# A change to a kernel

A Trainium2 kernel in raw Bass. Each change is traced through the code before it is run; then its result is given, and at the end why.

## The inputs

From the reference program:

~~~python
kernel_name = 'mk_sandwich_d1_jaxref_r4_72d827'
_drawn_inputs = setup_inputs
def setup_inputs(seed: int=0):
    np.random.seed(seed)
    _w = jnp.asarray
    def _L0_attn_setup():
        import jax, jax.numpy as jnp
        import numpy as np
        D_MODEL = 256
        NUM_HEADS = 16
        D_H = D_MODEL // NUM_HEADS
        BATCH, SEQ = (4, 512)
        key = jax.random.key(seed)
        kx, kq, kk, kv, ko = jax.random.split(key, 5)
        sigma = (2.0 / (D_MODEL + D_MODEL)) ** 0.5
        def trunc(k):
            return jax.random.truncated_normal(k, -3.0, 3.0, (D_MODEL, D_MODEL), dtype=jnp.float32) * sigma
        return {'x': jax.random.normal(kx, (BATCH, SEQ, D_MODEL), dtype=jnp.float32), 'Wq': trunc(kq), 'Wk': trunc(kk), 'Wv': trunc(kv), 'Wo': trunc(ko)}
    _L0_attn_in = _L0_attn_setup()
    def _L0_ffn_setup():
        import jax, jax.numpy as jnp
        import numpy as np
        ALPHA = 1.702
        LIMIT = 7.0
        TOP_K = 2
        key = jax.random.key(seed)
        ks = jax.random.split(key, 4)
        B, S, H, E, I = (2, 256, 256, 8, 512)
        return {'hidden_states': jax.random.normal(ks[0], (B, S, H), jnp.float32), 'router_weight': jax.random.normal(ks[1], (E, H), jnp.float32), 'router_bias': jnp.zeros((E,), jnp.float32), 'gate_up_proj': jax.random.normal(ks[2], (E, H, 2 * I), jnp.float32) * 0.02, 'gate_up_bias': jnp.zeros((E, 2 * I), jnp.float32), 'down_proj': jax.random.normal(ks[3], (E, I, H), jnp.float32) * 0.02, 'down_bias': jnp.zeros((E, H), jnp.float32)}
    _L0_ffn_in = _L0_ffn_setup()
    _d = {'L0_attn_x': _L0_attn_in['x'], 'L0_attn_Wq': _L0_attn_in['Wq'], 'L0_attn_Wk': _L0_attn_in['Wk'], 'L0_attn_Wv': _L0_attn_in['Wv'], 'L0_attn_Wo': _L0_attn_in['Wo'], 'L0_ffn_router_weight': _L0_ffn_in['router_weight'], 'L0_ffn_router_bias': _L0_ffn_in['router_bias'], 'L0_ffn_gate_up_proj': _L0_ffn_in['gate_up_proj'], 'L0_ffn_gate_up_bias': _L0_ffn_in['gate_up_bias'], 'L0_ffn_down_proj': _L0_ffn_in['down_proj'], 'L0_ffn_down_bias': _L0_ffn_in['down_bias']}
    _x0 = _d['L0_attn_x']
    _d['L0_attn_x'] = jax.random.normal(jax.random.fold_in(jax.random.key(seed), 1), (8, 1024, 256), dtype=_x0.dtype)
    del _x0
    return _d
def setup_inputs(seed=0):
    import zlib
    import numpy as np
    out = dict(_drawn_inputs(seed))
    spreads = {'L0_ffn_router_bias': (0.0, 0.486),
     'L0_ffn_gate_up_bias': (0.0, 0.1),
     'L0_ffn_down_bias': (0.0, 0.1)}
    factors = {}
    for name, (base, spread) in spreads.items():
        noise = np.random.default_rng([zlib.crc32(name.encode()), seed]).standard_normal(out[name].shape)
        drawn = base * np.exp(spread * noise) if base else spread * noise
        out[name] = jnp.asarray(drawn.astype(out[name].dtype))
    for name, factor in factors.items():
        out[name] = (out[name] * factor).astype(out[name].dtype)
    return out
~~~

## The kernel

This version passes the check below. Parts that the changes do not touch are left out, as marked.

~~~python
from contextlib import ExitStack
import concourse.bass as bass
from concourse import mybir
ALU = mybir.AluOpType
ACT = mybir.ActivationFunctionType
AX = mybir.AxisListType
F32 = mybir.dt.float32
BF16 = mybir.dt.bfloat16
I32 = mybir.dt.int32
U32 = mybir.dt.uint32
P = 128
QUAD = 32
B, S, D = 8, 1024, 256
T = B * S
H, DH = 16, 16
KT = D // P
HALF = 512
NB = HALF // P
SB = S // P
PARTS = 3
E, I = 8, 512
TOPK = 2
# ... lines 23 to 27 left out
MASKED = -1.0e30
ROWS = 6 * DH
ROWS_M = ROWS + 2
ROW = D + 5
REGION = T + P
TILES = T * TOPK // P + E
# ... lines 34 to 36 left out
def opening_stage(nc, const32, const16, c32, c16, gate_up_bias, down_bias, bias_parts, consts_in):
    with ExitStack() as ctx:
        c16_in = ctx.enter_context(nc.sbuf_tensor("c16_in", list(const16.shape), F32))
# ... lines 40 to 46 left out
        def _(sp):
            sp.dma_start(c32[:], const32).then_inc(consts_in, 16)
            sp.dma_start(c16_in[:], const16).then_inc(consts_in, 16)
# ... lines 50 to 55 left out
        def _(dve):
            dve.wait_ge(consts_in, 32)
            dve.tensor_copy(c16[:], c16_in[:]).then_inc(consts_in, 1)
# ... lines 59 to 67 left out
def first_stage(nc, x, wq_t, wk_t, wv_t, qk_parts, v_aug, consts):
    STORES = 4 * PARTS + 1
    STEPS = 2 * B
    ident = consts["ident"]
    with ExitStack() as ctx:
        def sb(name, shape, dt=F32):
            return ctx.enter_context(nc.sbuf_tensor(name, shape, dt))
        def sem(name):
            return ctx.enter_context(nc.semaphore(name))
# ... lines 77 to 85 left out
        xn_t = sb("xn_t", [P, 2, KT, HALF])
        rest = sb("rest", [P, 2, HALF])
        parts = sb("parts", [P, 2, PARTS, 4, HALF], BF16)
        vout = sb("vout", [P, 2, H, NB, 2 * DH])
        ps_t = ctx.enter_context(nc.psum_tensor("ps_t", [P, KT, HALF], F32))
        ps_m = ctx.enter_context(nc.psum_tensor("ps_m", [P, 4, HALF], F32))
# ... lines 92 to 97 left out
        v_ps, v_ready, ones = sem("v_ps"), sem("v_ready"), sem("ones")
        out_done = [sem(f"a_out{u}") for u in range(2)]
        x_t = x.rearrange("b (u c p) d -> b u p c d", u=2, p=P)
        v_t = v_aug.rearrange("(b h) p (u c) d -> b u p h (c d)", b=B, u=2)
        qk_t = qk_parts.rearrange("(b m h) w z d (u t) -> b u z w m h d t", b=B, m=2, u=2)
        block = ctx.enter_context(nc.Block())
        @block.sync
        def _(sp):
            for u in range(2):
                sp.dma_start(xin[:, u], x_t[0, u]).then_inc(x_in[u], 16)
            for j, w in enumerate((wq_t, wk_t)):
# ... lines 109 to 117 left out
            with sp.Fori(0, B - 1) as b:
# ... lines 119 to 127 left out
        def _(dve):
            dve.memset(vout[:], 1.0).then_inc(ones, 1)
# ... lines 130 to 154 left out
            with dve.Fori(0, B - 1) as b:
# ... lines 156 to 160 left out
        def _(act):
            act.wait_ge(ones, 1)
# ... lines 163 to 185 left out
            with act.Fori(0, B - 1) as b:
# ... lines 187 to 194 left out
        def _(pool):
            def root(n):
                pool.wait_ge(mv_ready, n + 1)
                pool.tensor_tensor(var[:], mv[:, :, 1], consts["eps"], ALU.add).then_inc(var_ready, 1)
                pool.wait_ge(var_ready, n + 1)
                pool.tensor_tensor(rstd[:], var[:], consts["power"], ALU.pow).then_inc(rstd_ready, 1)
# ... lines 201 to 209 left out
            with pool.Fori(0, B - 1) as b:
# ... lines 211 to 215 left out
        def _(pe):
# ... lines 217 to 233 left out
                    for k in range(KT):
                        last = pe.matmul(ps_v[:, c], xn_t[:, u, k, c * P:(c + 1) * P], w_v[:, k],
                                         start=(k == 0), stop=(k == KT - 1))
                last.then_inc(v_ps, 1)
            turn_over(0, 0)
            pe.wait_ge(weights_in, 48)
            q_and_k(0, 0)
            turn_over(1, 1)
            v(0, 0)
            with pe.Fori(0, B - 1) as b:
                for u in range(2):
                    n = b * 2 + 1 + u
                    q_and_k(n, 1 - u)
                    turn_over(n + 1, u)
# ... lines 248 to 264 stand in the diff
        def sem(name):
            return ctx.enter_context(nc.semaphore(name))
        qs = sb("qs", [P, SETS * 4, S], BF16)
        ks = sb("ks", [P, SETS * 4, S], BF16)
        vs = sb("vs", [P, SETS * 4, SB, 2 * DH])
        cmax = sb("cmax", [P, 2, NM])
        rmax = sb("rmax", [P, 2, SB])
        mpart = sb("mpart", [P, 2, SB], BF16)
        mrow = sb("mrow", [2 * SB, P], BF16)
# ... lines 274 to 279 stand in the diff
        loads = [sem(f"loads{s}") for s in range(SETS * 4)]
        rows_in = [sem(f"rows_in{s}") for s in range(SETS * 4)]
        ones, carried = sem("b_ones"), sem("b_carried")
        s_scores, s_cmax = sem("s_scores"), sem("s_cmax")
# ... lines 284 to 295 stand in the diff
        block = ctx.enter_context(nc.Block())
        @block.sync
        def _(sp):
            def load(n, slot):
                at = 0
                for z, often in ((0, 3), (1, 2), (2, 1)):
                    rows = slice(at, at + often * DH)
                    sp.dma_start(qs[rows, slot], qk_parts[n, 0, z:z + 1].broadcast_to([often, DH, S])).then_inc(loads[slot], 16)
                    sp.dma_start(ks[rows, slot], qk_parts[n, 1, 0:often]).then_inc(loads[slot], 16)
                    at += often * DH
                sp.dma_start(vs[:, slot], v_aug[n]).then_inc(loads[slot], 16)
            def turn(i, u, refill=True):
                quad = i * SETS + u
                for k in range(2):
                    sp.wait_ge(o_copied[k], quad + 2)
                sp.dma_start(o_t[quad], ot[:]).then_inc(o_out, 16)
                if refill:
                    for d in range(4):
                        load((quad + SETS) * 4 + d, u * 4 + d)
            for n in range(SETS * 4):
                load(n, n)
            with sp.Fori(0, LOOP - 1) as i:
                for u in range(SETS):
                    turn(i, u)
            for quad in range((LOOP - 1) * SETS, QUADS):
                turn(quad // SETS, quad % SETS, refill=quad + SETS < QUADS)
            sp.wait_ge(o_out, (QUADS + 1) * 16)
        @block.gpsimd
        def _(pool):
            def rows(n, slot):
                pool.wait_ge(rows_sb, n + 1)
                pool.wait_ge(carried, n + 1)
                pool.tensor_tensor(pad[:, 1:2], pad[:, 0:1], pad[:, 0:1], ALU.add).then_inc(carried, 1)
                pool.dma_start(qs[ROWS:ROWS_M, slot], mrow[:]).then_inc(rows_in[slot], 16)
            pool.memset(pad[:, 0:1], 0.0).then_inc(carried, 1)
            pool.wait_ge(carried, 1)
            pool.memset(ks[ROWS:ROWS_M], -1.0).then_inc(ones, 1)
            pool.wait_ge(ones, 1)
# ... lines 334 to 352 stand in the diff
                        if left is not None:
                            dve.wait_ge(*left)
# ... lines 355 to 363 stand in the diff
                dve.wait_ge(pv_done, (quad + 1) * NE + RP // 4)
                dve.tensor_copy(ot[:, HALF:S], ps_o[:, HALF:S]).then_inc(o_copied[1], 1)
            def turn(i, u, heads=4, first=False):
                quad = i * SETS + u
                if heads < 1:
                    second_bank_out(quad - 1)
                def last_quad_out(c):
                    if c == second_out and not first:
                        second_bank_out(quad - 1)
                def first_bank_out(c=first_out):
                    if c == first_out:
                        dve.wait_ge(pv_done, quad * NE + first_bank + RP // 4)
                        dve.wait_ge(o_out, quad * 16 + 16)
                        dve.tensor_copy(ot[:, 0:HALF], ps_o[:, 0:HALF]).then_inc(o_copied[0], 1)
# ... lines 378 to 384 stand in the diff
                    dve.wait_ge(rows_ps, HEADS)
                    slot, times = head(i, u, AHEAD + heads - 2)
                    dve.wait_ge(rows_in[slot], (times + 1) * 16)
                    dve.tensor_copy(mrow[:], rows_tile).then_inc(rows_sb, 1)
# ... lines 389 to 395 stand in the diff
                turn(quad // SETS, quad % SETS, heads=max(0, min(4, HEADS - quad * 4 - AHEAD)))
            second_bank_out(QUADS - 1)
        @block.scalar
        def _(act):
            act.preload_act_table(ACT.Exp)
            act.sem_inc(e_done, RE)
            def high(h, par):
                act.wait_ge(s_rmax, h + 1)
                act.activation(mpart[:, 0], rmax[:, par], ACT.Copy).then_inc(s_mhi, 1)
            def turn(i, u, heads=4):
                quad = i * SETS + u
                for c, (j, q0, w) in enumerate(EXPC):
                    act.wait_ge(pv_done, quad * NE + c + 1)
                    for s in range(4):
                        g = c * 4 + s
                        d, m = divmod(g, NM)
                        if m == HIGH_AT and d < (heads + 1 if 0 < heads < 4 else heads):
                            act.wait_ge(rows_ps, quad * 4 + AHEAD - 1 + d)
                            high(quad * 4 + AHEAD - 1 + d, (AHEAD - 1 + d) % 2)
                        act.wait_ge(e_scores, quad * NE * 4 + g + 1)
                        act.activation(pw[:, g % RP, 0:w], ps_e[:, g % RE, 0:w], ACT.Exp, scale=SCALE).then_inc(e_done, 1)
            for h in range(AHEAD - 1):
# ... lines 418 to 420 left out
            for turns in (range(0, E), range(E, LOOP)):
                with act.Fori(turns.start, turns.stop) as i:
                    if turns.start == 0:
                        load_expert(act, i)
                    for u in range(SETS):
                        turn(i, u)
            for quad in range(LOOP * SETS, QUADS):
                turn(quad // SETS, quad % SETS, heads=max(0, min(4, HEADS - quad * 4 - AHEAD)))
        @block.tensor
        def _(pe):
            pe.sem_inc(pv_done, RP // 4)
            def max_scores(h, slot, c, first=False):
                i, k0, w = MAXC[c]
                if not (first and c < RS):
# ... lines 435 to 446 stand in the diff
                    pe.transpose(rows_tile, mpart[:].rearrange("p z i -> p (z i)"), ident_b).then_inc(rows_ps, 1)
            def exp_scores(quad, slot, c, s):
# ... lines 449 to 468 stand in the diff
                        d, m = divmod(c * 4 + s, NM)
                        if d < heads:
                            slot, times = head(i, u, AHEAD + d)
                            if m == 0:
                                pe.wait_ge(loads[slot], (times + 1) * 7 * 16)
                            max_scores(quad * 4 + AHEAD + d, slot, m)
                        elif d == heads and m == TURN_AT and 0 < heads < 4:
                            pe.wait_ge(s_mlo, HEADS)
                            pe.transpose(rows_tile, mpart[:].rearrange("p z i -> p (z i)"), ident_b).then_inc(rows_ps, 1)
                        if c + 1 < NE:
                            exp_scores(quad, u * 4 + s, c + 1, s)
                        elif more:
# ... lines 481 to 489 stand in the diff
                    max_scores(h, h, c, first=(h == 0))
            pe.wait_ge(ones, 1)
# ... lines 492 to 502 stand in the diff
    def on(self, instruction):
        instruction.then_inc(self.sem, 1)
        self.n += 1
    def wait(self, engine):
        engine.wait_ge(self.sem, self.start + self.n)
def output_stage(nc, x, o_t, rden, wo_t, router_t, router_bias, x1, xs, consts, kept, bias_parts, biases, biases_in):
    STEPS = 2 * B
    CHAIN_A, CHAIN_B = 2, 14
    FIRST = 5
    base, table, expert_f = kept
    b_gu, b_dn = biases
    iota_e = consts["iota_e"]
    with ExitStack() as ctx:
        def sb(name, shape, dt=F32):
            return ctx.enter_context(nc.sbuf_tensor(name, shape, dt))
        def sem(name):
            return ctx.enter_context(nc.semaphore(name))
# ... lines 520 to 523 left out
        o_in = sb("o_in", [P, 2, KT, HALF])
        rd_in = sb("rd_in", [P, 2, KT, HALF])
        on = sb("on", [P, KT, HALF])
# ... lines 527 to 531 left out
        h_t = sb("h_t", [P, KT, HALF])
# ... lines 533 to 551 left out
        zeros = sb("zeros", [P, NB, ROW])
        zero_at = sb("zero_at", [P, E], I32)
        count = sb("count", [P, E])
        above = sb("above", [P, E, T // P])
# ... lines 556 to 563 left out
        ps_t = ctx.enter_context(nc.psum_tensor("c_ps_t", [P, KT, HALF], F32))
        ps_r = ctx.enter_context(nc.psum_tensor("ps_r", [P, HALF], F32))
        ps_k = ctx.enter_context(nc.psum_tensor("ps_k", [P, HALF], F32))
# ... lines 567 to 580 left out
        o_v = o_t.rearrange("(b t q) (s z d) (u c) -> b u t z q s d c", b=B, t=KT, s=4, z=2, u=2)
        den_v = o_t.rearrange("q (s r) t -> (q s) r t", s=4)[:, DH]
# ... lines 583 to 589 left out
        def _(sp):
            for k in range(2):
                sp.dma_start(den[:, k * HALF:(k + 1) * HALF], den_v[:, k * HALF:(k + 1) * HALF]).then_inc(den_in[k], 16)
# ... lines 593 to 598 left out
            def load_rden(b, u):
                for t in range(KT):
                    sp.dma_start(rd_in[:, u, t], rd_v[b, u, t].unsqueeze(1).broadcast_to([H // KT, DH, HALF])).then_inc(loads[u], 16)
# ... lines 602 to 609 left out
            for u in range(2):
                sp.wait_ge(rd_ready, u + 1)
                sp.dma_start(rden[:, u * HALF:(u + 1) * HALF], den[:, u * HALF:(u + 1) * HALF]).then_inc(rd_out[u], 16)
# ... lines 613 to 620 left out
            with sp.Fori(0, B - 1) as b:
# ... lines 622 to 629 left out
            for k in range(SPARE // NB):
                sp.dma_start(xs[DUMMY + k * NB * P:DUMMY + (k + 1) * NB * P, :].rearrange("(c p) d -> p c d", p=P),
                             zeros[:]).then_inc(zeros_out, 16)
# ... lines 633 to 635 left out
            for e in range(E):
                row = sp.value_load(zero_at[0:1, e:e + 1], min_val=0, max_val=E * REGION - P)
                sp.dma_start(xs[bass.ds(row, P), :], zeros[:, 0]).then_inc(zeros_out, 16)
# ... lines 639 to 642 left out
        def _(dve):
            dve.memset(sel[:, NB], 0.0)
            for e in range(E):
                last = dve.memset(base[:, e:e + 1], float(e * REGION))
            last.then_inc(base_set, 1)
            dve.memset(zeros[:], 0.0).then_inc(zeroed, 1)
            for u in range(2):
                dve.sem_inc(stored[u], 16)
            for k in range(2):
                dve.wait_ge(den_in[k], 16)
                dve.reciprocal(den[:, k * HALF:(k + 1) * HALF], den[:, k * HALF:(k + 1) * HALF]).then_inc(rd_ready, 1)
            dve.wait_ge(weights_in, 48)
            dve.wait_ge(base_set, 1)
            for u in range(2):
                last = dve.tensor_scalar(h[:, u, :, D + 4], consts["place"], float((u - 2) * TOPK * HALF), None, ALU.add)
# ... lines 658 to 671 left out
            def choose(n, mark):
                dve.wait_ge(r_ps, n + 1)
                mark.on(dve.tensor_tensor(logits[:], ps_rv, bias_r[:].unsqueeze(1).broadcast_to([P, NB, E]), ALU.add))
# ... lines 675 to 692 left out
                dve.tensor_tensor(sel[:, 0:NB], hot[:, :, 0], hot[:, :, 1], ALU.add).then_inc(sel_ready, 1)
            def place(n, u, mark):
                dve.wait_ge(ex_ready, n + 1)
                mark.on(dve.reduce_sum(total[:], ex[:], AX.X))
# ... lines 697 to 702 left out
                mark.on(dve.tensor_scalar(h[:, u, :, D + 4], h[:, u, :, D + 4], float(2 * TOPK * HALF), None, ALU.add))
                dve.wait_ge(k_ps, n + 1)
                mark.on(dve.tensor_tensor(pos[:], ps_kv, base.unsqueeze(1).broadcast_to([P, NB, E]), ALU.add))
                mark.wait(dve)
                mark.on(dve.tensor_tensor(base, base, ps_k[:, NB * E:(NB + 1) * E], ALU.add))
# ... lines 708 to 711 left out
                mark.on(dve.reduce_sum(slot_f[:].rearrange("p c k -> p (c k)"), prod[:].rearrange("p c k e -> p (c k) e"), AX.X))
                mark.wait(dve)
                dve.tensor_copy(slot_i[:, u], slot_f[:].rearrange("p c k -> p (c k)")).then_inc(slots_ready, 1)
            def turn(n, u, ahead=None, before=True):
                a, r = Marks(chain_a, n * CHAIN_A), Marks(chain_b, (n - 1) * CHAIN_B)
                dve.wait_ge(w_ps, n + 1)
                moments(a, lambda c: ps_w[:, u, c], 0)
                dve.wait_ge(mv_ready, n * 2 + 1)
                dve.tensor_scalar(minus[:], mv[:, 0, :, 0], -1.0, None, ALU.mult).then_inc(minus_ready, 1)
                if ahead is not None:
                    normalise(n + 1, ahead, 1 - u)
                dve.wait_ge(centred, n + 1)
                dve.wait_ge(rstd_ready, n * 2 + 1)
                dve.wait_ge(stored[u], (n - u) * 8 + 16)
                dve.wait_ge(x_loads[u], (n - u) * 8 + 16)
                for c in range(NB):
                    last = dve.scalar_tensor_tensor(x1_sb[:, u, c], y[:, c], rstd[:, 0, c:c + 1], xin[:, u, c], ALU.mult, ALU.add)
                last.then_inc(x1_ready, 1)
                dve.wait_ge(x1_ready, n + 1)
                moments(a, lambda c: x1_sb[:, u, c], 1)
                if before:
                    choose(n - 1, r)
                    place(n - 1, 1 - u, r)
                    assert r.n == CHAIN_B, r.n
                dve.wait_ge(h_free, n + 1)
                dve.wait_ge(rstd_ready, n * 2 + 2)
                for c in range(NB):
                    last = dve.tensor_scalar(h[:, u, c, 0:D], x1_sb[:, u, c], mv[:, 1, c, 0:1], rstd[:, 1, c:c + 1], ALU.subtract, ALU.mult)
                last.then_inc(h_ready, 1)
                assert a.n == CHAIN_A, a.n
            normalise(0, 0, 0)
            turn(0, 0, ahead=0, before=False)
            with dve.Fori(0, B - 1) as b:
                turn(b * 2 + 1, 1, ahead=b + 1)
                turn(b * 2 + 2, 0, ahead=b + 1)
            turn(STEPS - 1, 1)
# ... lines 748 to 751 left out
            dve.tensor_copy(zero_at[:], base).then_inc(zero_at_ready, 1)
            mark = Marks(chain_b, STEPS * CHAIN_B)
            mark.on(dve.tensor_tensor(count[:], base, consts["region"], ALU.subtract))
            mark.wait(dve)
            mark.on(dve.tensor_tensor(above[:], count[:].unsqueeze(2).broadcast_to([P, E, T // P]),
                                      consts["tile_at"][:, 0:T // P].unsqueeze(1).broadcast_to([P, E, T // P]), ALU.is_gt))
            mark.wait(dve)
            mark.on(dve.reduce_sum(n_tiles[:], above[:], AX.X))
            mark.wait(dve)
            mark.on(dve.tensor_tensor(upto[:], n_tiles[:].unsqueeze(1).broadcast_to([P, E, E]),
                                      consts["not_after"].rearrange("p (e f) -> p e f", f=E), ALU.mult))
            mark.on(dve.tensor_scalar(step[:], n_tiles[:], -float(P), float(REGION), ALU.mult, ALU.add))
            mark.wait(dve)
            mark.on(dve.reduce_sum(ends[:], upto[:], AX.X))
            mark.wait(dve)
            mark.on(dve.tensor_tensor(past[:], ends[:].unsqueeze(1).broadcast_to([P, ENTRIES, E]),
                                      consts["tile"].unsqueeze(2).broadcast_to([P, ENTRIES, E]), ALU.is_le))
            mark.wait(dve)
            mark.on(dve.tensor_tensor(moved[:], past[:], step[:].unsqueeze(1).broadcast_to([P, ENTRIES, E]), ALU.mult))
            mark.on(dve.reduce_sum(entry[:, 1], past[:], AX.X))
            mark.wait(dve)
            mark.on(dve.reduce_sum(entry[:, 0], moved[:], AX.X))
            mark.wait(dve)
            mark.on(dve.tensor_tensor(table[:, 0], entry[:, 0], consts["tile_at"], ALU.add))
# ... lines 776 to 778 left out
        def _(act):
# ... lines 780 to 783 left out
            def turn(n, u, before=True):
                act.wait_ge(minus_ready, n + 1)
                for c in range(NB):
                    last = act.activation(y[:, c], ps_w[:, u, c], ACT.Identity, bias=minus[:, c:c + 1])
                last.then_inc(centred, 1)
                if before:
                    exponentials(n - 1)
                act.wait_ge(t_ps, n + 1)
                act.activation(h_t[:], ps_t[:], ACT.Copy).then_inc(t_ready, 1)
            turn(0, 0, before=False)
            with act.Fori(0, B - 1) as b:
                turn(b * 2 + 1, 1)
                turn(b * 2 + 2, 0)
            turn(STEPS - 1, 1)
            exponentials(STEPS - 1)
        @block.gpsimd
        def _(pool):
            def root(n, k):
                pool.wait_ge(mv_ready, n * 2 + k + 1)
                pool.tensor_tensor(var[:, k], mv[:, k, :, 1], consts["eps"], ALU.add).then_inc(var_ready, 1)
                pool.wait_ge(var_ready, n * 2 + k + 1)
                pool.tensor_tensor(rstd[:, k], var[:, k], consts["power"], ALU.pow).then_inc(rstd_ready, 1)
            def scatter(n, u, half):
                if half == 0:
                    pool.wait_ge(slots_ready, n + 1)
                    pool.tensor_tensor(pad[:, 4 + u:5 + u], consts["row"], consts["row"], ALU.add)
# ... lines 810 to 812 left out
            def turn(n, u, done=None, before=True):
                root(n, 0)
                if done is not None:
                    scatter(n - 2, u, 1)
                root(n, 1)
                if done is not None:
                    pool.wait_ge(scattered[u], done * NB * TOPK * 16)
                pool.sem_inc(h_free, 1)
                if before:
                    scatter(n - 1, 1 - u, 0)
            pool.memset(b_gu[:], 0.0).then_inc(rows_zero, 1)
            pool.memset(b_dn[:], 0.0).then_inc(rows_zero, 1)
            turn(0, 0, before=False)
            turn(1, 1)
            with pool.Fori(0, B - 1) as b:
                turn(b * 2 + 2, 0, done=b + 1)
                turn(b * 2 + 3, 1, done=b + 1)
# ... lines 830 to 835 left out
        def _(pe):
# ... lines 837 to 843 left out
            def rank(n):
                pe.wait_ge(sel_ready, n + 1)
                pe.matmul(ps_k[:, 0:(NB + 1) * E], consts["before_b"], sel[:].rearrange("p c e -> p (c e)"), start=True, stop=False)
                for f in range(NB):
                    last = pe.matmul(ps_k[:, (f + 1) * E:(NB + 1) * E].rearrange("p (c e) -> p c e", e=E), consts["ones_b"],
                                     sel[:, f:f + 1].broadcast_to([P, NB - f, E]), start=False, stop=(f == NB - 1))
                last.then_inc(k_ps, 1)
            def route(n, u):
                pe.wait_ge(h_ready, n + 1)
                for k in range(KT):
                    for c in range(NB):
                        last = pe.transpose(ps_t[:, k, c * P:(c + 1) * P], h[:, u, c, k * P:(k + 1) * P], consts["ident"])
# ... lines 856 to 861 left out
            def turn(n, u, ahead=True, before=True):
                if ahead:
                    project(n + 1, 1 - u)
                if before:
                    rank(n - 1)
                route(n, u)
            project(0, 0)
            turn(0, 0, before=False)
            with pe.Fori(0, B - 1) as b:
                turn(b * 2 + 1, 1)
                turn(b * 2 + 2, 0)
            turn(STEPS - 1, 1, ahead=False)
            rank(STEPS - 1)
def expert_stage(nc, xs, ys, weights, biases, loaded, consts, table, expert_f):
# ... lines 876 to 878 left out
    with ExitStack() as ctx:
        def sb(name, shape, dt=F32):
            return ctx.enter_context(nc.sbuf_tensor(name, shape, dt))
        def sem(name):
            return ctx.enter_context(nc.semaphore(name))
# ... lines 884 to 903 left out
        ps_y = ctx.enter_context(nc.psum_tensor("ps_y", [P, 2, HALF], F32))
# ... lines 905 to 921 left out
        def _(sp):
# ... lines 923 to 930 left out
            with sp.Fori(0, TILES // 2) as i:
# ... lines 932 to 938 left out
        def _(dve):
# ... lines 940 to 943 left out
            def gate_of(n, u):
# ... lines 945 to 947 left out
                dve.tensor_tensor(raw[:, 0], ps_g[:, u, 0], bias[:, 0, 0:I], ALU.add).then_inc(gate_taken, 1)
# ... lines 949 to 951 left out
            def destine(n, i, u):
# ... lines 953 to 956 left out
                dve.tensor_tensor(place[:, bass.ds(n, 1)], xin[:, u, D + 4:D + 5], is_it[:, u, 1:2], ALU.add).then_inc(taken, 1)
                dve.wait_ge(part_ready, n + 1)
                dve.reduce_sum(weight[:, bass.ds(n, 1)], part_of[:, u], AX.X).then_inc(taken, 1)
            for u in range(2):
                destine(u, 0, u)
            with dve.Fori(0, TILES // 2) as i:
                j = i * 2
                for u in range(2):
# ... lines 965 to 968 left out
                    dve.tensor_tensor(raw[:, 1], ps_g[:, u, 1], bias[:, 0, I:2 * I], ALU.add).then_inc(up_taken, 1)
# ... lines 970 to 973 left out
                    dve.scalar_tensor_tensor(mid[:], up[:], 1.0, gate[:, u], ALU.add, ALU.mult).then_inc(mid_ready, 1)
# ... lines 975 to 979 left out
        def _(act):
            act.preload_act_table(ACT.Sigmoid)
            def rows(n, u):
                act.wait_ge(xt_ps, n + 1)
                act.activation(x_t[:, u], ps_x[:], ACT.Copy).then_inc(xt_ready, 1)
# ... lines 985 to 988 left out
            rows(0, 0)
            rows(1, 1)
            sigmoid(0, 0)
            with act.Fori(0, TILES // 2) as i:
                j = i * 2
                for u in range(2):
# ... lines 995 to 997 left out
                    rows(n + 2, u)
# ... lines 999 to 1004 left out
        def _(pool):
            def send(n, u):
                pool.wait_ge(y_ready, n + 1)
                pool.tensor_tensor(place_now[:, u:u + 1], place[:, bass.ds(n, 1)], consts["zero"].bitcast(I32), ALU.add).then_inc(place_ready, 1)
                pool.wait_ge(place_ready, n + 1)
                pool.wait_ge(carried, n + 1)
                pool.tensor_tensor(pad[:], consts["zero"], consts["zero"], ALU.add).then_inc(carried, 1)
# ... lines 1012 to 1018 left out
            with pool.Fori(1, TILES // 2) as i:
# ... lines 1020 to 1026 left out
        def _(pe):
            def expert_of(n):
                return pe.value_load(table[0:1, 1, bass.ds(n, 1)], min_val=0, max_val=E - 1)
            def gate_or_up(n, u, e, half, first=False):
                if not first:
# ... lines 1032 to 1037 left out
            def turn_rows(u):
                for k in range(KT):
                    last = pe.transpose(ps_x[:, k], xin[:, u, k * P:(k + 1) * P], consts["ident"])
                last.then_inc(xt_ps, 1)
            pe.wait_ge(biases_in, 2 * PARTS * 16)
            for k in range(2 * E):
                if k >= 4:
                    pe.wait_ge(bias_taken[k % 2], (k - 4) // 2 + 1)
                pe.matmul(ps_g[:, k // 2 % 2, k % 2], consts["ones_b"][0:3 * QUAD], b_gu[0:3 * QUAD, k // 2, k % 2 * I:(k % 2 + 1) * I],
# ... lines 1047 to 1054 left out
            gate_or_up(0, 0, e, 0, first=True)
            gate_or_up(0, 0, e, 1, first=True)
# ... lines 1057 to 1059 left out
            with pe.Fori(0, TILES // 2) as i:
                for u in range(2):
# ... lines 1062 to 1065 left out
                    for k in range(KI):
                        last = pe.transpose(ps_h[:, k * P:(k + 1) * P], act_h[:, u, k * P:(k + 1) * P], consts["ident"])
# ... lines 1068 to 1076 left out
                    pe.matmul(ps_y[:, u, 0:D], consts["ones_b"][0:3 * QUAD], b_dn[0:3 * QUAD, bass.ds(e, 1)],
                              start=False, stop=True).then_inc(y_ps, 1)
def combine_stage(nc, ys, x1, out):
    with ExitStack() as ctx:
        def sb(name, shape, dt=F32):
            return ctx.enter_context(nc.sbuf_tensor(name, shape, dt))
        def sem(name):
            return ctx.enter_context(nc.semaphore(name))
        CHAIN = 2
        rows = sb("rows", [P, 2, NB, TOPK, D])
# ... lines 1087 to 1105 left out
        def _(sp):
            def load_rows(b, u):
                sp.dma_start(rows[:, u].rearrange("p c k d -> p c (k d)"), ys_v[b, u]).then_inc(rows_in[u], 16)
# ... lines 1109 to 1116 left out
            with sp.Fori(0, B - 1) as b:
# ... lines 1118 to 1127 left out
        def _(pool):
# ... lines 1129 to 1131 left out
            with pool.Fori(0, B) as b:
                for u in range(2):
# ... lines 1134 to 1136 left out
                    pool.tensor_tensor(res[:, u], normed[:, u], x1_in[:, u], ALU.add).then_inc(added, 1)
        @block.scalar
        def _(act):
            act.preload_act_table(ACT.Sqrt)
            with act.Fori(0, 2 * B) as n:
# ... lines 1142 to 1144 left out
        def _(dve):
            dve.sem_inc(normed_ready, 1)
            with dve.Fori(0, B) as b:
                for u in range(2):
# ... lines 1149 to 1152 left out
                    dve.tensor_tensor(both[:], rows[:, u, :, 0], rows[:, u, :, 1], ALU.add).then_inc(both_ready, 1)
# ... lines 1154 to 1170 left out
def ffn_attention_kernel(nc, x, wq_t, wk_t, wv_t, wo_t, router_t, router_bias, gate_up, gate_up_bias, down, down_bias,
                         const32, const16, out):
    def scratch(name, shape, dt=F32):
        return nc.dram_tensor(name, shape, dt, kind="Internal").ap()
    qk_parts = scratch("qk_parts", [B * H, 2, PARTS, DH, S], BF16)
    v_aug = scratch("v_aug", [B * H, P, SB, 2 * DH])
    o_t = scratch("o_t", [B * H // 4, P, S])
    rden = scratch("rden", [B * H, S])
    x1 = scratch("x1", [T, D])
    xs = scratch("xs", [DUMMY + SPARE * P, ROW])
    ys = scratch("ys", [TOPK * (T + 1), D])
    bias_parts = scratch("bias_parts", [E * (2 * I + D) // P, PARTS, P], BF16)
    with ExitStack() as ctx:
        def sb(name, shape, dt=F32):
            return ctx.enter_context(nc.sbuf_tensor(name, shape, dt))
        c32 = sb("c32", list(const32.shape))
        c16 = sb("c16", list(const16.shape), BF16)
        expert_f = sb("expert_f", [P, ENTRIES])
        base = sb("base", [P, E])
        table = sb("table", [P, 2, ENTRIES], I32)
        w_gu = sb("w_gu", [P, E, KT, 2 * I])
        w_dn = sb("w_dn", [P, E, KI, D])
        consts_in, weights_in, biases_in = (ctx.enter_context(nc.semaphore(n)) for n in (
            "consts_in", "expert_weights_in", "expert_biases_in"))
        def load_expert(engine, e):
            for to, of in ((w_gu, gate_up), (w_dn, down)):
                engine.dma_start(to[:, bass.ds(e, 1)], of[bass.ds(e, 1)].rearrange("e (k p) n -> p e k n", p=P)).then_inc(weights_in, 16)
        opening_stage(nc, const32, const16, c32, c16, gate_up_bias, down_bias, bias_parts, consts_in)
        consts, at = {}, 0
# ... lines 1200 to 1209 stand in the diff
                     bias_parts, (b_gu, b_dn), biases_in)
        expert_stage(nc, xs, ys, (w_gu, w_dn), (b_gu, b_dn), (weights_in, biases_in), consts, table, expert_f)
        combine_stage(nc, ys, x1, out)
COLUMNS = (("ident", P), ("iota_e", E), ("row", 1), ("region", E), ("tile_at", ENTRIES), ("tile", ENTRIES),
           ("not_after", E * E), ("eps", NB), ("power", NB), ("place", NB), ("zero", 1))
def constants():
    import numpy as np
    index = np.arange(P)
    wide = {
        "ident": np.eye(P), "iota_e": np.arange(E), "row": index.reshape(P, 1), "region": np.arange(E) * REGION,
        "tile_at": np.arange(ENTRIES) * P, "tile": np.arange(ENTRIES),
        "not_after": (np.arange(E)[None, :] <= np.arange(E)[:, None]).reshape(-1),
        "place": TOPK * (index[:, None] + P * np.arange(NB)[None, :] + 1), "zero": np.zeros(1),
        "eps": np.full(NB, EPS), "power": np.full(NB, -0.5),
    }
    const32 = np.concatenate([np.broadcast_to(wide[n].astype(np.float32).reshape(-1 if wide[n].ndim == 1 else P, w)
# ... lines 1226 to 1232 stand in the diff
    import numpy as np
    import concourse.bacc as bacc
    from concourse.bass_utils import run_bass_kernel_spmd
    const32, const16 = constants()
    arrays = {
        "x": L0_attn_x, "wq_t": np.asarray(L0_attn_Wq).T, "wk_t": np.asarray(L0_attn_Wk).T,
        "wv_t": np.asarray(L0_attn_Wv).T, "wo_t": np.asarray(L0_attn_Wo).T,
        "router_t": np.asarray(L0_ffn_router_weight).T, "router_bias": L0_ffn_router_bias,
        "gate_up": L0_ffn_gate_up_proj, "gate_up_bias": L0_ffn_gate_up_bias,
        "down": L0_ffn_down_proj, "down_bias": L0_ffn_down_bias, "const32": const32, "const16": const16,
    }
    nc = bacc.Bacc("TRN2", target_bir_lowering=False, num_devices=1)
    given, args = {}, []
    for name, a in arrays.items():
        given["in_" + name] = np.ascontiguousarray(a)
# ... lines 1248 to 1252 left out
~~~

## The check

Each version is built for the chip and then run in the instruction-level simulator with its race detector on. The run must end, and the outputs must be finite and agree with the reference within bounds. A version can fail by a data race, a semaphore race, a deadlock, NaN or inf, wrong values, a read of memory that it has not written, or a refusal by the build. The simulator fills memory that was never written with NaN and refuses most reads of bytes that still belong to an earlier tile.

## Change 1, to the kernel above

~~~diff
--- before.py
+++ after.py
@@ -248,17 +248,20 @@
                     v(n, 1 - u)
             q_and_k(STEPS - 1, 1)
             v(STEPS - 1, 1)
-def attention_stage(nc, qk_parts, v_aug, o_t, ident_b, mask_qk, mask_kq, load_expert):
+def attention_stage(nc, qk_parts, v_aug, o_t, ident_b, after, load_expert):
     HEADS, QUADS = B * H, B * H // 4
     SETS, AHEAD = 3, 6
     MAXC = [(i, k0, min(HALF, (i + 1) * P - k0)) for i in range(SB) for k0 in range(0, (i + 1) * P, HALF)]
     EXPC = [(j, q0 := max(j * P, bank * HALF), (bank + 1) * HALF - q0)
             for bank in range(2) for j in range(SB) if j * P < (bank + 1) * HALF]
     NM, NE = len(MAXC), len(EXPC)
-    RS, RE, RP = 3, 3, 12
+    RS, RE, RP, RJ = 3, 3, 16, 4
     HIGH_AT = 7
     LOOP = QUADS // SETS
     TURN_AT = 2 * RS + 1
+    LOWEST = -3.0e38
+    DIAGONAL = [c for c, (j, q0, w) in enumerate(EXPC) if q0 == j * P]
+    ND = len(DIAGONAL)
     with ExitStack() as ctx:
         def sb(name, shape, dt=F32):
             return ctx.enter_context(nc.sbuf_tensor(name, shape, dt))
@@ -274,6 +277,7 @@
         pw = sb("pw", [P, RP, HALF])
         ot = sb("ot", [P, S])
         pad = sb("b_pad", [P, 2])
+        summed = sb("summed", [P, RJ, HALF], BF16)
         ps_s = ctx.enter_context(nc.psum_tensor("ps_s", [P, RS, HALF], F32))
         ps_e = ctx.enter_context(nc.psum_tensor("ps_e", [P, RE, HALF], F32))
         ps_o = ctx.enter_context(nc.psum_tensor("ps_o", [P, S], F32))
@@ -284,12 +288,12 @@
         s_rmax, s_mhi, s_mlo = sem("s_rmax"), sem("s_mhi"), sem("s_mlo")
         rows_ps, rows_sb = sem("rows_ps"), sem("rows_sb")
         e_scores, e_done = sem("e_scores"), sem("e_done")
-        pv_done = sem("pv_done")
+        pv_done, cut_done = sem("pv_done"), sem("cut_done")
         o_copied = [sem(f"o_copied{k}") for k in range(2)]
         o_out = sem("o_out")
         rows_tile = ps_s[0:2 * SB, RS - 1, 0:P // 2].bitcast(BF16)
         first_bank = sum(q0 < HALF for j, q0, w in EXPC)
-        first_out, second_out = 11, 2
+        first_out, second_out = 11, 5
         def head(i, u, d):
             far = u * 4 + d
             return far % (SETS * 4), i + far // (SETS * 4)
@@ -334,19 +338,41 @@
             def low(n, par):
                 pool.wait_ge(s_mhi, n + 1)
                 pool.tensor_tensor(mpart[:, 1], rmax[:, par], mpart[:, 0], ALU.subtract).then_inc(s_mlo, 1)
-            with pool.Fori(0, LOOP) as i:
-                for d in range(SETS * 4):
-                    low(i * SETS * 4 + d, d % 2)
-                    rows(i * SETS * 4 + d, d)
-            for n in range(LOOP * SETS * 4, HEADS):
+            def cut(quad, k):
+                c = DIAGONAL[k]
+                at = c * 4 % RP
+                pool.wait_ge(e_done, quad * NE * 4 + c * 4 + 4 + RE)
+                diagonal = pw[:, at:at + 4, 0:P]
+                pool.affine_select(diagonal, diagonal, [[0, 4], [1, P]], ALU.is_ge, 0.0, base=0,
+                                   channel_multiplier=-1).then_inc(cut_done, 1)
+            def turn(i, u, heads=4):
+                quad = i * SETS + u
+                cut(quad, 0)
+                for d, (before, between) in enumerate((((), (1,)), ((2, 3), ()), ((), ()), ((4, 5), (6,)))):
+                    for k in before:
+                        cut(quad, k)
+                    if d < heads:
+                        low(quad * 4 + AHEAD - 1 + d, (AHEAD - 1 + d) % 2)
+                    for k in between:
+                        cut(quad, k)
+                    if d < heads:
+                        n, (slot, times) = quad * 4 + AHEAD - 1 + d, head(i, u, AHEAD - 1 + d)
+                        rows(n, slot)
+                cut(quad, 7)
+            for n in range(AHEAD - 1):
                 low(n, n % 2)
-                rows(n, n % (SETS * 4))
+                rows(n, n)
+            for i in range(LOOP):
+                for u in range(SETS):
+                    turn(i, u)
+            for quad in range(LOOP * SETS, QUADS):
+                turn(quad // SETS, quad % SETS, heads=max(0, min(4, HEADS - quad * 4 - AHEAD + 1)))
         @block.vector
         def _(dve):
             for k in range(2):
                 dve.sem_inc(o_copied[k], 1)
             dve.sem_inc(o_out, 16)
-            def maxima(h, par, rows=True, left=None, after=None):
+            def maxima(h, par, rows=True, left=None, then=None):
                 for c, (i, k0, w) in enumerate(MAXC):
                     if c == TURN_AT and rows:
                         dve.wait_ge(rows_ps, h)
@@ -355,9 +381,16 @@
                         dve.tensor_copy(mrow[:], rows_tile).then_inc(rows_sb, 1)
                     dve.wait_ge(s_scores, h * NM + c + 1)
                     dst = rmax[:, par, i:i + 1] if i < NB else cmax[:, par, c:c + 1]
-                    dve.reduce_max(dst, ps_s[:, c % RS, 0:w], AX.X).then_inc(s_cmax, 1)
-                    if after:
-                        after(c)
+                    if k0 + w == (i + 1) * P:
+                        n = h * NM + c
+                        if n >= RJ:
+                            dve.wait_ge(s_cmax, n - RJ + 1)
+                        dve.tensor_tensor_reduce(summed[:, n % RJ, 0:w], ps_s[:, c % RS, 0:w], after[:, HALF - w:HALF], 1.0, LOWEST,
+                                                 ALU.add, ALU.max, dst).then_inc(s_cmax, 1)
+                    else:
+                        dve.reduce_max(dst, ps_s[:, c % RS, 0:w], AX.X).then_inc(s_cmax, 1)
+                    if then:
+                        then(c)
                 dve.wait_ge(s_cmax, (h + 1) * NM)
                 dve.reduce_max(rmax[:, par, NB:SB], cmax[:, par, NB:NM].rearrange("p (i k) -> p i k", k=2), AX.X).then_inc(s_rmax, 1)
             def second_bank_out(quad):
@@ -378,7 +411,7 @@
                 for d in range(AHEAD, AHEAD + heads):
                     slot, times = head(i, u, d - 2)
                     maxima(quad * 4 + d, d % 2, left=(rows_in[slot], (times + 1) * 16),
-                           after={AHEAD: last_quad_out, AHEAD + 1: first_bank_out}.get(d))
+                           then={AHEAD: last_quad_out, AHEAD + 1: first_bank_out}.get(d))
                 if heads < 2:
                     first_bank_out()
                 if 0 < heads < 4:
@@ -389,7 +422,7 @@
             for h in range(AHEAD):
                 maxima(h, h % 2, rows=(h > 0), left=(rows_in[h - 2], 16) if h >= 2 else None)
             turn(0, 0, first=True)
-            with dve.Fori(0, LOOP - 1) as i:
+            for i in range(LOOP - 1):
                 for u in range(1, SETS + 1):
                     turn(i, u)
             for quad in range((LOOP - 1) * SETS + 1, QUADS):
@@ -435,12 +468,8 @@
                     pe.wait_ge(s_cmax, h * NM + c - RS + 1)
                 if c == TURN_AT + 1 and not first:
                     pe.wait_ge(rows_sb, h)
-                masked = k0 + w == (i + 1) * P
-                last = pe.matmul(ps_s[:, c % RS, 0:w], qs[0:ROWS, slot, i * P:(i + 1) * P], ks[0:ROWS, slot, k0:k0 + w],
-                                 start=True, stop=not masked)
-                if masked:
-                    last = pe.matmul(ps_s[:, c % RS, w - P:w], ident_b, mask_qk, start=False, stop=True)
-                last.then_inc(s_scores, 1)
+                pe.matmul(ps_s[:, c % RS, 0:w], qs[0:ROWS, slot, i * P:(i + 1) * P], ks[0:ROWS, slot, k0:k0 + w],
+                          start=True, stop=True).then_inc(s_scores, 1)
                 if c == TURN_AT and not first:
                     pe.wait_ge(s_mlo, h)
                     pe.wait_ge(s_cmax, h * NM + TURN_AT + 2 - RS)
@@ -449,20 +478,21 @@
                 j, q0, w = EXPC[c]
                 g = c * 4 + s
                 pe.wait_ge(e_done, quad * NE * 4 + g + 1)
-                masked = q0 == j * P
-                last = pe.matmul(ps_e[:, g % RE, 0:w], ks[0:ROWS_M, slot, j * P:(j + 1) * P], qs[0:ROWS_M, slot, q0:q0 + w],
-                                 start=True, stop=not masked)
-                if masked:
-                    last = pe.matmul(ps_e[:, g % RE, 0:P], ident_b, mask_kq, start=False, stop=True)
-                last.then_inc(e_scores, 1)
+                pe.matmul(ps_e[:, g % RE, 0:w], ks[0:ROWS_M, slot, j * P:(j + 1) * P], qs[0:ROWS_M, slot, q0:q0 + w],
+                          start=True, stop=True).then_inc(e_scores, 1)
             def weigh(quad, u, c):
                 j, q0, w = EXPC[c]
-                pe.wait_ge(e_done, quad * NE * 4 + c * 4 + 4 + RE)
+                if c in (0, first_bank):
+                    pe.wait_ge(o_copied[c // first_bank], quad + 1)
+                if c in DIAGONAL:
+                    pe.wait_ge(cut_done, quad * ND + DIAGONAL.index(c) + 1)
+                else:
+                    pe.wait_ge(e_done, quad * NE * 4 + c * 4 + 4 + RE)
                 for s in range(4):
                     last = pe.matmul(ps_o[s * QUAD:(s + 1) * QUAD, q0:q0 + w], vs[:, u * 4 + s, j], pw[:, (c * 4 + s) % RP, 0:w],
                                      start=(j == 0), stop=(c + 1 in (first_bank, NE)))
                 last.then_inc(pv_done, 1)
-            def turn(i, u, heads=4, more=True):
+            def turn(i, u, heads=4, more=True, first=False):
                 quad = i * SETS + u
                 for c in range(NE):
                     for s in range(4):
@@ -481,9 +511,10 @@
                             slot, times = head(i, u, 4 + s)
                             pe.wait_ge(rows_in[slot], (times + 1) * 16)
                             exp_scores(quad + 1, slot, 0, s)
-                    if c in (0, first_bank):
-                        pe.wait_ge(o_copied[c // first_bank], quad + 1)
-                    weigh(quad, u, c)
+                    if c > 0:
+                        weigh(quad, u, c - 1)
+                    elif not first:
+                        weigh(quad - 1, (u - 1) % SETS, NE - 1)
             for h in range(AHEAD):
                 pe.wait_ge(loads[h], 7 * 16)
                 for c in range(NM):
@@ -492,11 +523,13 @@
             for s in range(4):
                 pe.wait_ge(rows_in[s], 16)
                 exp_scores(0, s, 0, s)
-            with pe.Fori(0, LOOP) as i:
-                for u in range(SETS):
-                    turn(i, u)
-            for quad in range(LOOP * SETS, QUADS):
+            turn(0, 0, first=True)
+            with pe.Fori(0, LOOP - 1) as i:
+                for u in range(1, SETS + 1):
+                    turn(i + u // SETS, u % SETS)
+            for quad in range((LOOP - 1) * SETS + 1, QUADS):
                 turn(quad // SETS, quad % SETS, heads=max(0, min(4, HEADS - quad * 4 - AHEAD)), more=quad + 1 < QUADS)
+            weigh(QUADS - 1, (QUADS - 1) % SETS, NE - 1)
 class Marks:
     def __init__(self, sem, start):
         self.sem, self.start, self.n = sem, start, 0
@@ -1200,10 +1233,10 @@
         for name, width in COLUMNS:
             consts[name] = c32[:, at:at + width]
             at += width
-        for n, name in enumerate(("ident_b", "ones_b", "before_b", "mask_qk", "mask_kq")):
+        for n, name in enumerate(("ident_b", "ones_b", "before_b")):
             consts[name] = c16[:, n * P:(n + 1) * P]
         first_stage(nc, x, wq_t, wk_t, wv_t, qk_parts, v_aug, consts)
-        attention_stage(nc, qk_parts, v_aug, o_t, consts["ident_b"], consts["mask_qk"], consts["mask_kq"], load_expert)
+        attention_stage(nc, qk_parts, v_aug, o_t, consts["ident_b"], c16[:, 3 * P:3 * P + HALF], load_expert)
         b_gu = sb("b_gu", [P, E, 2 * I], BF16)
         b_dn = sb("b_dn", [P, E, D], BF16)
         output_stage(nc, x, o_t, rden, wo_t, router_t, router_bias, x1, xs, consts, (base[:], table, expert_f),
@@ -1226,7 +1259,7 @@
                                               if wide[n].ndim > 1 else wide[n].astype(np.float32)[None, :], (P, w))
                               for n, w in COLUMNS], axis=1)
     after = index[None, :] > index[:, None]
-    const16 = np.concatenate([np.eye(P), np.ones((P, P)), after, np.where(after, MASKED, 0), np.where(after.T, MASKED, 0)], axis=1)
+    const16 = np.concatenate([np.eye(P), np.ones((P, P)), after, np.zeros((P, HALF - P)), np.where(after, MASKED, 0)], axis=1)
     return np.ascontiguousarray(const32), const16.astype(np.float32)
 def kernel(L0_attn_x, L0_attn_Wq, L0_attn_Wk, L0_attn_Wv, L0_attn_Wo, L0_ffn_router_weight, L0_ffn_router_bias,
            L0_ffn_gate_up_proj, L0_ffn_gate_up_bias, L0_ffn_down_proj, L0_ffn_down_bias):
~~~

### Trace

1. Hunks in order.
   - Signature: one `after` AP replaces both masks. `RP` goes 12→16; `RJ = 4`, `LOWEST`, `DIAGONAL`, `ND` are new.
   - SBUF gains `summed` [128,4,512] BF16. Semaphore `cut_done` is new. `second_out` goes 2→5.
   - Pool: `cut` (affine_select over `pw`), interleaved with `low`/`rows`, unrolled in Python.
   - Vector: `tensor_tensor_reduce` for the diagonal chunk, parameter renamed `then`, loop unrolled.
   - Tensor: mask matmuls removed from `ps_s` and `ps_e`; `weigh` waits on `cut_done` and runs one c later; first turn peeled, tail `weigh` added.
   - Constants: `const16` becomes 128·3+384+128 = 896 columns.

2. Space. Attention stage bytes: qs and ks 24576 each, vs 12288, pw 32768, ot 4096, summed 4096, small tensors about 460, so about 102860. Outer: weights 65536+32768, c16 1792, and c32, table, expert_f, base about 3.7 KB if `ENTRIES` is near 138 (its line is left out). The sum is about 206.6 KB against about 212,800 bytes, more than 5 KiB clear. PSUM keeps 3+3+2 banks.

3. Do the mask columns line up? c16 holds eye 0–127, ones 128–255, `after` 256–383, zeros 384–767, mask 768–895. The view `c16[:, 3 * P:3 * P + HALF]` is 384 zeros followed by the mask. `after[:, HALF - w:HALF]` for w=128 is the mask alone; for w=512 it is 384 zeros and the mask. The diagonal block of a chunk with `k0 + w == (i + 1) * P` is its last 128 columns, so the alignment holds. `before_b` keeps columns 256–383.

4. Is the new Vector operation legal? One input is PSUM fp32, the other SBUF BF16; the Trainium skill's PSUM page allows only one PSUM tensor input, and there is one. The output is SBUF, and the accumulator goes to fp32 `rmax`/`cmax`. -1e30 and -3e38 are finite in fp32, and -1e30 fits BF16. The maximum is only a softmax shift shared by numerator and denominator, so rounding in it would cancel. The argument order cannot be confirmed from the page; add, max, 1.0 scale and a lowest start fit the intended use.

5. Does `summed` race with itself? n = h·12+c; slot n%4. Before a write, `dve.wait_ge(s_cmax, n - RJ + 1)` covers instruction n-4, the latest possible earlier user. Every c increments `s_cmax`, reduce_max ones included. `n >= RJ` is a Python test; DVE's `for i in range(LOOP - 1)` makes n an integer.

6. Diagonal chunks. `EXPC`: c=0..3 are j=0..3 in bank 0; c=4..11 are j=0..7 in bank 1. q0 equals j·128 at c=0,1,2,3,8,9,10,11, so ND=8 and k=0..7 match the pool's eight cuts per quad. `at` is 0,4,8,12,0,4,8,12; each window ends at or before 16.

7. Cut polarity: rows of `pw` are keys, columns queries. The pattern value is -p + q, `is_ge` 0 keeps q≥p and fills 0 elsewhere. The removed mask was `after.T`, hitting key > query: same set. Could exp of an unmasked later key overflow? Weights give q and k of about unit variance over DH=16; scaled scores are near unit size, so the excess over the row maximum is a few units. Selection replaces the value; nothing is multiplied by inf.

8. Ring of `pw`. 48 chunks per quad is a multiple of 16, so g%16 continues across quads. ACT waits `pv_done >= quad*12+c+1`; four initial credits mean weigh C-4 finished, exactly the former holder of the slots. Cut waits `e_done >= quad*48+c*4+4+3`, all four exps. Weigh then waits `cut_done >= quad*8+index+1`, which follows those exps transitively, including columns beyond 128 that only ACT wrote. Non-diagonal c=4..7 keep the e_done wait. No unordered pair.

9. Delayed weigh and deadlock, a middle quad, by PE position g.
   - End g=3: weigh(quad-1,11) needs cut 7 of quad-1, which follows `rows(quad*4+4)`. That needs DVE's copy in maxima(quad*4+5), fed by the transpose at the previous quad's g=43. Met.
   - DVE at c=5 of d=0 waits on that weigh, issued at g=3, before score 5. `second_out=5` exists for this; with 2, DVE would wait before position 3's weigh yet after score 2, still within the three-bank slack. Either way now ordered.
   - g=7: `s_mlo` needs low(quad*4+5), behind cut 0 (exps 0–3). ACT does high before exp 7, and exps 0–6 have scores issued through position 6 and slots freed by quad-1's c=8,9.
   - End g=11: weigh 1 needs cut 1 (exps 4–7), between low and rows; met after g=7.
   - g=19: low d=1 stands behind cuts 2,3 (exps 8–15), whose slots were freed by quad-1's c=10,11; exps 16–18 need weigh(quad,0), done at g=7. Met.
   - g=31: exps to 30 need weigh 3 at end g=19. Met.
   - g=43: low d=3 behind cuts 4,5 (exps to 39); exps to 42 need weigh 6 at end g=31. Cut 6 needs exp 43, after high at 43, and stands after low. No cycle.

10. Does exp_scores starve? At position g it needs e_done for chunk g+1; for c+1 that needs weigh c-3, while c-2 is already issued. One c of slack remains, supplied by RP=16.

11. Output copies. Weigh 0 and 4 carry their `o_copied` waits inside `weigh`. first_bank_out at d=1, c=11 (g=23) needs weigh 3, issued at end g=19. Weigh 4 at end g=23 needs second_bank_out(quad-1) from g=5. SP refills after `o_copied` quad+2, hence after weigh(quad,11); `vs` stays intact for the late weigh. Loads for quad+2, needed at g=24, follow the copy at g=5.

12. Ends. Pool: 5 heads up front, 30 quads × 4 = 125, quad 30 has 128-120-6+1 = 3, total 128; quad 31 only cuts. ACT's `heads + 1` gives 3 at quad 30. PE: quad 0 peeled without a weigh, Fori covers 1..27 with `u // SETS`, then 28..31, then the last weigh; 384 in all. Quad 30's extra transpose waits `s_mlo` 128, after low d=2. DVE's quad 31 calls second_bank_out(30) first, then the first bank after weigh(31,3).

13. Do removed mask matmuls take a wait with them? None; each score increment moves to the sole matmul, now `start=True, stop=True`. The masked scores in `ps_e` are cut later; those in `ps_s` are masked in the reduction. Every column read is written.

14. Weighing. No fault met. The riskiest access is Pool's in-place cut of `pw` between ACT and PE; `pe.wait_ge(cut_done, quad * ND + DIAGONAL.index(c) + 1)` closes it, and the Pool order was walked without a cycle. Residual doubt lies in the builder's handling of `tensor_tensor_reduce`. The version is expected to pass.

Verdict before the run: it passes the check (chance of passing: 84 in 100).

### Result

The version passed the check. It also gave the right result on a Trainium2 chip.

## Why change 1 passed

A near version failed with a data race:

~~~text
RaceCondition: Single-core race (core 0)
WRITE(summed) without proper synchronization with prior op WRITE(summed) which is DVE instruction #279, but this WRITE is only synchronized with DVE instructions through #278.
Prior Instruction I-2713 : DVE TENSOR_TENSOR_REDUCE_ADD_MAX wait:S[s_scores]>=1 out=[dt.bfloat16@summed_set:[[512, 128], [1, 128]], dt.float32@rmax_set:[[16, 128], [1, 1]]] in=[dt.float32@ps_s_set:[[1536, 128], [1, 128]], dt.bfloat16@c16_set+768:[[896, 128], [1, 128]], -300000000000000000000000000000000000000, 1] isa_opcode=174 verify=True op_name=TENSOR_TENSOR_REDUCE_ADD_MAX rd1_en=True subdim=0 shape=CustomDveShape.TTSS imm2=0.0 row=1 perf_max=0 stateful=False 
[cut]
~~~

From that version to this one:

~~~diff
--- before.py
+++ after.py
@@ -256,5 +256,5 @@
             for bank in range(2) for j in range(SB) if j * P < (bank + 1) * HALF]
     NM, NE = len(MAXC), len(EXPC)
-    RS, RE, RP = 3, 3, 16
+    RS, RE, RP, RJ = 3, 3, 16, 4
     HIGH_AT = 7
     LOOP = QUADS // SETS
@@ -278,5 +278,5 @@
         ot = sb("ot", [P, S])
         pad = sb("b_pad", [P, 2])
-        summed = sb("summed", [P, HALF], BF16)
+        summed = sb("summed", [P, RJ, HALF], BF16)
         ps_s = ctx.enter_context(nc.psum_tensor("ps_s", [P, RS, HALF], F32))
         ps_e = ctx.enter_context(nc.psum_tensor("ps_e", [P, RE, HALF], F32))
@@ -383,5 +383,8 @@
                     dst = rmax[:, par, i:i + 1] if i < NB else cmax[:, par, c:c + 1]
                     if k0 + w == (i + 1) * P:
-                        dve.tensor_tensor_reduce(summed[:, 0:w], ps_s[:, c % RS, 0:w], after[:, HALF - w:HALF], 1.0, LOWEST,
+                        n = h * NM + c
+                        if n >= RJ:
+                            dve.wait_ge(s_cmax, n - RJ + 1)
+                        dve.tensor_tensor_reduce(summed[:, n % RJ, 0:w], ps_s[:, c % RS, 0:w], after[:, HALF - w:HALF], 1.0, LOWEST,
                                                  ALU.add, ALU.max, dst).then_inc(s_cmax, 1)
                     else:
~~~

The easiest break is the scratch output of `tensor_tensor_reduce`. Nothing reads `summed`, yet every diagonal chunk writes it. The near version had one buffer, `summed[:, 0:w]`, and its diagonal write had no `s_cmax` wait of its own.

Its message names `I-2713`, waiting `S[s_scores]>=1`: head 0, chunk 0. It is DVE #279, and the later write is synchronized only through #278. The later instruction is not printed; it is likely chunk 1 of the same head. That chunk waits only for `s_scores` 2, and PE skips its `s_cmax` wait under `first and c < RS`, so nothing carries the completion of chunk 0 to it.

Here `summed` has `RJ = 4` slots, so chunks 0 to 3 write different bytes. From n = 4 on, `dve.wait_ge(s_cmax, n - RJ + 1)` precedes each diagonal write. For n = 5, slot 1, the wait is for 2, so chunk 1 has completed. Every chunk adds one to `s_cmax`, reduce_max ones too, so the count matches n.

The deciding rule, that two writes of the same bytes on one DVE queue need a covering wait or an explicit drain between them, is drawn from the message. The Trainium skill's Vector engine page states the related fact that the DRAIN after every DVE op makes no same-engine read-after-write safe. The near version's effect on a chip is not run.

The trace in hindsight. No step that bears on the verdict proved false. Step 12 says that quad 0 is peeled "without a weigh", which is wrong as worded: `first=True` drops only the weigh at c=0, and that turn still issues weighs 0 to 10, as its total of 384 requires. Step 5 decided it: slot `n%4` with a wait covering instruction n-4, and `s_cmax` raised by every chunk. The slots and the wait are what the near version lacked (it raised `s_cmax` too), although step 14 ranked the `pw` cut as the riskier access. The recounts hold: 896 constant columns, 8 diagonal chunks, 128 heads on Pool, 384 weighs.

Step 4 guessed the argument order of `tensor_tensor_reduce`; the passing result settles it, and the near message prints `TENSOR_TENSOR_REDUCE_ADD_MAX` with the two constants. Step 2 assumed `ENTRIES` from a left-out line, and the build settles that space suffices. Step 7's score sizes rested on unprinted normalisation and `SCALE`; the finite, correct outputs settle that no overflow reached them for these inputs.

To carry over. When a fused Vector reduction gains an elementwise output that nobody reads, treat that scratch as a real write: check that a wait that covers the earlier write, or an explicit drain, comes before each reuse of its bytes, even on the same engine.
